# A change to a kernel

A Trainium2 kernel in raw Bass. Each change is traced through the code before it is run; then its result is given, and at the end why.

## The kernel

This version passes the check below. Parts that the changes do not touch are left out, as marked.

~~~python
from contextlib import ExitStack
import numpy as np
import concourse.bass as bass
from concourse import mybir
ALU = mybir.AluOpType
ACT = mybir.ActivationFunctionType
AX = mybir.AxisListType
F32 = mybir.dt.float32
BF16 = mybir.dt.bfloat16
F16 = mybir.dt.float16
I32 = mybir.dt.int32
I16 = mybir.dt.int16
U32 = mybir.dt.uint32
P = 128
# ... lines 15 to 26 left out
class Steps:
    def __init__(self, eng, sem):
        self.eng, self.sem, self.n, self.i, self.per, self.start = eng, sem, 0, None, 0, 0
# ... lines 30 to 35 left out
    def put(self, ins):
        ins.then_inc(self.sem, 1)
        self.n += 1
        return self.n
    def need(self, n=None):
        n = self.n if n is None else n
        self.eng.wait_ge(self.sem, n if self.i is None else self.i * self.per + n)
# ... lines 43 to 45 left out
def two_layers_kernel(nc, x, itok, ctxT, ctxO, mask, w_redT, wgT, W1, b1, W2, b2,
                      WqT, bq, WkT, bk, WvT, bv, bvc, WoT, bo, gate_w, up_w, down_w, s_in, s_in_down, out):
    NT, D = x.shape
    NB, S = ctxT.shape[1], ctxT.shape[3]
    DC = D // P
    E1 = NB
# ... lines 52 to 56 left out
    JS = P // NB
    JU = JS // 2
    PU = P // 2
    NCH = -(-((S + E1 * (JU - 1)) // JU) // 2)
    NCH = -(-NCH // 2) * 2
    NG = -(-NCH // 4)
    NIX = 4 * NG + 8
# ... lines 64 to 81 left out
    XB = NB + 1
# ... lines 83 to 87 left out
    with es:
        def sb(name, shape, dt=F32, stack=es):
            return stack.enter_context(nc.sbuf_tensor(name, shape, dt))
        def sem(name):
            return es.enter_context(nc.semaphore(name))
        def sem2(name):
            return [sem(f"{name}{h}") for h in range(2)]
        bank = [es.enter_context(nc.psum_tensor(f"bank{i}", [P, 512], F32)) for i in range(2)]
        quad = es.enter_context(nc.psum_tensor("quad", [P, 4, 512], F32))
        bank += [quad[:, i] for i in range(4)]
        bank += [es.enter_context(nc.psum_tensor(f"bank{i}", [P, 512], F32)) for i in range(6, 8)]
        ident = sb("ident", [P, P])
        identb = sb("identb", [P, P], BF16)
        ones = sb("ones", [P, P])
        before = sb("before", [P, P])
        iota_c = sb("iota_c", [P, P])
        iota_r = sb("iota_r", [P, 1])
        iota_ri = sb("iota_ri", [P, 1], I32)
        onesb = sb("onesb", [P, P], BF16)
        beforeb = sb("beforeb", [P, P], BF16)
        jslot = sb("jslot", [P, JS, NB])
# ... lines 109 to 114 left out
        CW = S + 2 * E2
# ... lines 116 to 126 left out
        maskS = sb("maskS", [P, 2, S])
# ... lines 128 to 130 left out
        boundc = sb("boundc", [P, 5])
        boundm = sb("boundm", [10, 1])
        mrow = sb("mrow", [P, 3, 2])
        flag = sb("flag", [1, 1], I32)
        ea = ExitStack()
        W1s = sb("W1s", [P, E2, DC, H2], F32, ea)
        W2s = sb("W2s", [P, E2, HC2, D], F32, ea)
        b1s = sb("b1s", [P, E2, H2], F32, ea)
        b2s = sb("b2s", [P, E2, D], F32, ea)
        itoki = sb("itoki", [P, 2], I32, ea)
        itf = sb("itf", [P, 2], F32, ea)
        neg = sb("neg", [P, 2], F32, ea)
        ohs = sb("ohs", [P, 2, E1], F32, ea)
        chki = sb("chki", [E1, 1], I32, ea)
        chkf = sb("chkf", [E1, 1], F32, ea)
        chkb = sb("chkb", [E1, P], F32, ea)
        cse = sb("cse", [P, 2, E1], F32, ea)
        posq = sb("posq", [P, 2, E1], F32, ea)
        pos1 = sb("pos1", [P, 2], F32, ea)
        pos1i = sb("pos1i", [P, 4], I32, ea)
        pos1f = sb("pos1f", [P, 4], F32, ea)
        sp1 = sb("sp1", [P, 2], F32, ea)
        lmat = sb("lmat", [P, 2, P], F32, ea)
        rmat = sb("rmat", [P, 2, NIX], F32, ea)
        pm16i = sb("pm16i", [P, 1], I32, ea)
        pmS = sb("pmS", [P, 1], F32, ea)
        valid = sb("valid", [P, NIX], F32, ea)
        inv = sb("inv", [P, NIX], F32, ea)
        idxf = sb("idxf", [P, NIX], F32, ea)
        idxu = sb("idxu", [P, NIX], U32, ea)
        nid1 = sb("nid1", [P, NIX], F32, ea)
        ecmp = W2s[0:1, E2 - 2:E2].rearrange("p e c d -> p (e c d)")[:, 0:2 * NIX * E1].rearrange("p (n e) -> p n e", e=E1)
        ecf = sb("ecf", [1, 2 * NIX], F32, ea)
        eci = sb("eci", [1, 2 * NIX], I32, ea)
        wredT_s = sb("wredT_s", [GR, D], F32, ea)
        wgT_s = sb("wgT_s", [GR, E2], F32, ea)
        wg2 = sb("wg2", [GR, E2], F32, ea)
        rnorm = sb("rnorm", [P, 2, E2], F32, ea)
        NXG = 4
        wmean = sb("wmean", [GR, 2], F32, ea)
        gwp = sb("gwp", [P, DC, 32], F32, ea)
        xg = [sb(f"xg{h}", [P, 4, D], F32, ea) for h in range(NXG)]
        bcmp = sb("bcmp", [1, 2, NSX, E2], F32, ea)
        row = [sb(f"row{h}", [P, 4, ROWW], F32, ea) for h in range(3)]
        xn0 = sb("xn0", [P, 4, D], F32, ea)
        xts = sb("xts", [P, 2, 4, DC, P], F32, ea)
        xt = xts[:, 0]
        bst = sb("bst", [P, 2, 4, 6], F32, ea)
        mv = sb("mv", [P, 3, 4, 2], F32, ea)
        rs = sb("rs", [P, 2, 4], F32, ea)
        nmr = sb("nmr", [P, 2, 4], F32, ea)
        lgt = sb("lgt", [P, 4, 2 * E2], F32, ea)
        ohb = sb("ohb", [P, 4, E2], BF16, ea)
        m8 = sb("m8", [P, 4, 8], F32, ea)
        i8 = sb("i8", [P, 4, 8], U32, ea)
        amf = sb("amf", [P, 4], F32, ea)
        oh = sb("oh", [P, 4, E2], F32, ea)
        cnt = sb("cnt", [P, E2], F32, ea)
        pq = sb("pq", [P, 4, E2], F32, ea)
        pf = sb("pf", [P, 4], F32, ea)
        pi = sb("pi", [P, 3, 4], U32, ea)
        zi = sb("zi", [1, E2], I32, ea)
        nck = sb("nck", [P, 4, E2], F32, ea)
        ncki = sb("ncki", [P, E2], I32, ea)
        bt = sb("bt", [1, 4, NSX], F32, ea)
        b_row = sb("b_row", [1, NSX], I32, ea)
        b_exp = sb("b_exp", [1, NSX], I32, ea)
        hid = sb("hid", [P, 4, H2], F32, ea)
        xz = [hid[:].rearrange("p u h -> p (u h)").rearrange("p (u z c t) -> p u z c t", u=4, z=2, c=DC),
              xts[:].rearrange("p k u c t -> p (k u c t)").rearrange("p (u z c t) -> p u z c t", u=4, z=2, c=DC)]
        ctxN = W1s[:].rearrange("p e c h -> p (e c h)").rearrange("p (e c d) -> p e c d", e=NB, c=DC)
        hidT = sb("hidT", [P, 2, HC2, P], F32, ea)
        gexT = hidT[:].rearrange("p k c t -> p k (c t)")
        lmx = sb("lmx", [P, 4], F32, ea)
        dl = sb("dl", [P, 4, E2], F32, ea)
        th = sb("th", [P, 4, E2], F32, ea)
        num = sb("num", [P, 4, E2], F32, ea)
        den = sb("den", [P, 4, E2], F32, ea)
        sco = sb("sco", [P, 4, 4], F32, ea)
        niF = sb("niF", [P, 2, 4], F32, ea)
        niU = sb("niU", [P, 3, 4], U32, ea)
        oT = xts[:, 1].rearrange("p u c t -> p u (c t)")
        ea.close()
        ec = ExitStack()
        X2 = sb("X2", [P, NXT, XW], F32, ec)
        st2 = sb("st2", [P, NXT, 6], F32, ec)
        mv2 = sb("mv2", [P, NXT, 2], F32, ec)
        sd2 = sb("sd2", [P, NXT], F32, ec)
        rs2 = sb("rs2", [P, NXT], F32, ec)
        nm2 = sb("nm2", [P, NXT], F32, ec)
        gmx = sb("gmx", [P, 12], F32, ec)
        gT = sb("gT", [P, DC, FF], BF16, ec)
        uT = sb("uT", [P, DC, FF], BF16, ec)
        dT = sb("dT", [P, FT, D], BF16, ec)
        ec2 = ExitStack()
        wq = sb("wq", [P, 3 * FT * D], BF16, ec2)
        wblk = sb("wblk", [P, 6, NWB], F32, ec2)
        wt = sb("wt", [P, 3 * FT * D // SLOTS], F32, ec2)
        wb1 = sb("wb1", [P, 3 * FT * D // SLOTS], F16, ec2)
        xn3 = sb("xn3", [P, 2, D], F32, ec2)
        xt3 = sb("xt3", [P, DC, S], F32, ec2)
        ctxo = sb("ctxo", [P, D], F32, ec2)
        ctxoT = sb("ctxoT", [P, DC, P], F32, ec2)
        fo = sb("fo", [P, 2, D], F32, ec2)
        ec2.close()
        NQ = 2 * FF
        hh = [sb(f"hh{h}", [P, NQ], F32, ec) for h in range(2)]
        hf = sb("hf", [P, 2 * NQ], F16, ec)
        hq = [sb(f"hq{h}", [P, NQ], BF16, ec) for h in range(2)]
        sb("room", [P, 384], F32, ec)
        wblkb = sb("wblkb", [P, NWB], BF16, ec)
        rsum = sb("rsum", [P, NH], F32, ec)
        xqT = sb("xqT", [P, 4, DC, P], BF16, ec)
        sb("gap", [P, 176], F32, ec)
        wraw = sb("wraw", [P, 3, FT * D], F32, ec)
# ... lines 246 to 248 left out
        cb = sb("cb", [P, DC, S], F32, eg)
        QT = sb("QT", [P, DC, S], F32, eg)
        KB = sb("KB", [P, DC, HG * S], F32, eg)
        V = sb("V", [P, 2, NH * VW], F32, eg)
        sm = sb("sm", [P, 2, 4, S], F32, eg)
# ... lines 254 to 259 left out
        nQT = [sb(f"nQT{h}", [P, DC, S], F32, en) for h in range(2)]
        nKB = [sb(f"nKB{h}", [P, DC, 2 * KW], F32, en) for h in range(2)]
        own2 = sb("own2", [P, 2], F32, en)
        nVB = [sb(f"nVB{h}", [P, NH // 2, 2 * VW], F32, en) for h in range(2)]
        nS = [sb(f"nS{h}", [P, NH, KW], F32, en) for h in range(2)]
        nM = [sb(f"nM{h}", [P, NH], F32, en) for h in range(2)]
        nC = [sb(f"nC{h}", [P, D], F32, en) for h in range(2)]
        nPT = [sb(f"nPT{h}", [P, 4, 2 * P], F32, en) for h in range(2)]
        en.close()
        sil = sb("sil", [P, 2, FF], F32, ec)
        hqT = sb("hqT", [P, 2, FT, P], BF16, ec)
        yo = sb("yo", [P, 2, 2, D], F32, ec)
        ec.close()
        row_parts = [slice(1, 3), slice(3, 9), slice(9, NTILE + 1)]
        done_parts = [slice(1, 9), slice(9, NTILE - 3), slice(NTILE - 3, NTILE + 1)]
        spare = ctxs[:].rearrange("p e c s -> p (e c s)")
        def carve(o, n, dt):
            return spare[:, o:o + n].bitcast(dt)
        NBX, NBH = 4 * D // BLOCK, 2 * NQ // BLOCK
        absx = [carve(0, 2 * D, BF16), carve(7424, 2 * D, BF16)]
        absh = carve(512, NQ, BF16)
        x4s = [x4[:].rearrange("p u d -> p (u d)"), spare[:, 6400:6400 + 4 * D]]
        xb = [carve(7936, 2 * D, BF16), carve(8448, 2 * D, BF16)]
        hb = wraw[:, 0, :].bitcast(BF16)
        halfx = [carve(4352, 256, BF16), carve(4608, 128, BF16), carve(4736, 64, BF16)]
        halfh = [carve(2560, 1024, BF16), carve(3584, 512, BF16), carve(4096, 256, BF16)]
        big, sc16 = carve(4800, 160, BF16), carve(4960, 160, F16)
        sc32, scb = carve(5120, 320, F32), carve(5440, 160, BF16)
        xf = carve(5600, 2 * D, F16)
        inv16 = carve(6112, 160, F16)
        def top(a):
            return a.bitcast(BF16).rearrange("p (n t) -> p n t", t=2)[:, :, 1]
        scored, turned = quad[:, :, 0:2 * P], quad[:, :, 2 * P:4 * P]
        s_const, s_itok, s_w, s_gatew, s_zero0 = sem("s_const"), sem("s_itok"), sem("s_w"), sem("s_gatew"), sem("s_zero0")
# ... lines 294 to 299 stand in the diff
        s_cen, s_gw, s_gwc, s_get, s_gex, s_eci, s_wm, s_wp = [
            sem(n) for n in ("s_cen", "s_gw", "s_gwc", "s_get", "s_gex", "s_eci", "s_wm", "s_wp")]
        s_mm, s_x1, s_oh, s_rk, s_pos = sem("s_mm"), sem("s_x1"), sem("s_oh"), sem("s_rk"), sem("s_pos")
        s_ziv, s_zd, s_btab = sem("s_ziv"), sem("s_zd"), sem("s_btab")
        s_ld, s_sc2 = [[sem(f"{n}{k}") for k in range(3)] for n in ("s_ld", "s_sc2")]
        s_dl, s_th, s_xb, s_tb, s_xtb = sem("s_dl"), sem("s_th"), sem("s_xb"), sem("s_tb"), sem("s_xtb")
        s_h1, s_hb, s_ge, s_ht, s_hte, s_o, s_ot, s_x2 = (sem("s_h1"), sem("s_hb"), sem("s_ge"), sem("s_ht"), sem("s_hte"),
                                                          sem("s_o"), sem("s_ot"), sem("s_x2"))
        s_bdone = sem("s_bdone")
        s_rsc, s_rb, s_rbt = sem("s_rsc"), sem("s_rb"), sem("s_rbt")
        s_idle = sem("s_idle")
        s_cw, s_kbz = sem("s_cw"), sem("s_kbz")
        s_cx = [sem(f"s_cx{k}") for k in range(3)]
        s_csd = sem("s_csd")
        s_cb, s_cxn, s_ct, s_cxt, s_ck, s_cke, s_cq, s_cqe, s_cv, s_cve = [
            sem(n) for n in ("s_cb", "s_cxn", "s_ct", "s_cxt", "s_ck", "s_cke", "s_cq", "s_cqe", "s_cv", "s_cve")]
        s_S, s_sub, s_exp, s_pT, s_pTe, s_pv, s_cn, s_cT, s_cTe, s_wo, s_fin = [
            sem(n) for n in ("s_S", "s_sub", "s_exp", "s_pT", "s_pTe", "s_pv", "s_cn", "s_cT", "s_cTe", "s_wo", "s_fin")]
        s_add = sem("s_add")
        s_cdone = sem("s_cdone")
        s_wr = sem("s_wr")
        s_ctx, s_bnd, s_bndT, s_flag, s_vg, s_vn = [sem(n) for n in ("s_ctx", "s_bnd", "s_bndT", "s_flag", "s_vg", "s_vn")]
        n_cb, n_xn, n_ct, n_xt, n_kv, n_kb, n_q, n_qe = [sem(n) for n in ("n_cb", "n_xn", "n_ct", "n_xt", "n_kv", "n_kb", "n_q", "n_qe")]
        n_kc, n_va, n_bo = s_cke, s_cve, s_wo
        n_S, n_add, n_fo, n_sub, n_exp, n_pT, n_pTe, n_pv = [sem(n) for n in ("n_S", "n_add", "n_fo", "n_sub", "n_exp", "n_pT", "n_pTe", "n_pv")]
        n_cn, n_cT, n_cTe, n_wo, n_fin = [sem(n) for n in ("n_cn", "n_cT", "n_cTe", "n_wo", "n_fin")]
        s_wl, s_wq, s_wT, s_wTe = [sem(n) for n in ("s_wl", "s_wq", "s_wT", "s_wTe")]
        s_dst, s_dsd, s_xq, s_xqT, s_xqe, s_gm, s_um, s_sil, s_hq, s_hT, s_hTe, s_dn, s_y = [
            sem(n) for n in ("s_dst", "s_dsd", "s_xq", "s_xqT", "s_xqe", "s_gm", "s_um", "s_sil", "s_hq", "s_hT", "s_hTe",
                             "s_dn", "s_y")]
        s_h, s_gs, s_nm2, s_x4 = sem("s_h"), sem("s_gs"), sem("s_nm2"), sem("s_x4")
        s_ax, s_ah = sem("s_ax"), sem("s_ah")
        s_out = sem2("s_out")
# ... lines 333 to 338 stand in the diff
            def load_expert(e):
                sp.dma_start(W1s[:, bass.ds(e, 1)], W1[:, bass.ds(e, 1)]).then_inc(s_w, 16)
                sp.dma_start(W2s[:, bass.ds(e, 1)], W2[:, bass.ds(e, 1)]).then_inc(s_w, 16)
            sp.dma_start(itoki[:], itok).then_inc(s_itok, 16)
            sp.dma_start(wredT_s[:], w_redT).then_inc(s_gatew, 16)
            sp.dma_start(wgT_s[:], wgT).then_inc(s_gatew, 16)
            for b0 in range(0, NB, 4):
                sp.dma_start(ctxN[:, b0:b0 + 4], ctxO[:, b0:b0 + 4]).then_inc(s_ctn[b0 // 8], 16)
            for b0 in range(0, NB, 4):
                sp.dma_start(ctxs[:, b0:b0 + 4, :, 0:S], ctxT[:, b0:b0 + 4]).then_inc(s_ctx, 16)
            sp.wait_ge(s_const, N_CONST)
            sp.dma_start(rows_d[E2 * R2:E2 * R2 + P, :], zeros[:, 0:ROWW]).then_inc(s_zero0, 16)
            for k in range(NXG):
                sp.wait_ge(s_gath[k], 64)
            sp.dma_start(b1s[:], b1.rearrange("e h -> (e h)").partition_broadcast(P).rearrange("p (e h) -> p e h", e=E2)).then_inc(s_w, 16)
            sp.dma_start(b2s[:], b2.rearrange("e h -> (e h)").partition_broadcast(P).rearrange("p (e h) -> p e h", e=E2)).then_inc(s_w, 16)
            sp.dma_start(WqS[:], WqT).then_inc(s_cw, 16)
            sp.dma_start(WkS[:], WkT).then_inc(s_cw, 16)
            sp.dma_start(WvS[:], WvT).then_inc(s_cw, 16)
            sp.dma_start(WoS[:], WoT).then_inc(s_cw, 16)
            sp.dma_start(bqS[:], bq).then_inc(s_cw, 16)
            sp.dma_start(bkS[:], bk).then_inc(s_cw, 16)
            sp.dma_start(bvS[:], bv.partition_broadcast(P)).then_inc(s_cw, 16)
# ... lines 362 to 370 stand in the diff
                r = sp.value_load(zi[0:1, e:e + 1], min_val=0, max_val=E2 * R2)
                sp.dma_start(rows_d[bass.ds(r, P), :], zeros[:, 0:ROWW]).then_inc(s_zd, 16)
            sp.wait_ge(s_zero0, 16)
            sp.wait_ge(s_btab, 1)
            first = [sp.value_load(b_row[0:1, u:u + 1], min_val=0, max_val=E2 * R2) for u in range(2)]
            for k in range(3):
                sp.wait_ge(s_scat[k], 16 * sum(count1(g) for g in range(k, NG, 3)))
            sp.wait_ge(s_zd, 16 * E2)
            for u in range(2):
                sp.dma_start(row[0][:, u, :], rows_d[bass.ds(first[u], P), :]).then_inc(s_ld[0], 16)
            def load_group(g, h):
                for u in range(4):
                    r = sp.value_load(b_row[0:1, bass.ds(g * 4 + u, 1)], min_val=0, max_val=E2 * R2)
                    sp.dma_start(row[h][:, u, :], rows_d[bass.ds(r, P), :]).then_inc(s_ld[h], 16)
            for h in range(1, 3):
                load_group(h, h)
            for n, w in enumerate((gate_w, up_w, down_w)):
                sp.dma_start(wraw[:, n, :], w.rearrange("p t d -> p (t d)")).then_inc(s_wr, 16)
            with sp.Fori(0, NTR - 1) as i:
                for h in range(3):
                    sp.wait_ge(s_sc2[h], i * 64 + 64)
                    load_group(i * 3 + (h + 3), h)
            sp.wait_ge(s_sc2[0], 64 * NTR)
            load_group(NG2 - 1, 0)
            for h in range(3):
                sp.wait_ge(s_ld[h], 64 * NTR + (0 if h else 64))
                sp.wait_ge(s_sc2[h], 64 * NTR + (0 if h else 64))
            sp.wait_ge(s_bdone, 3)
            for t, n, k in [(0, 2, 0), (2, 2, 1), (4, 4, 1)] + [(t, 4, 2) for t in range(8, NTILE, 4)]:
                if t == 2:
                    sp.wait_ge(s_cx[0], 16)
# ... lines 402 to 412 left out
        def _(pool):
            st = Steps(pool, s_p)
            pool.iota(iota_c[:], pattern=[[1, P]], base=0, channel_multiplier=0,
                      allow_small_or_imprecise_dtypes=True).then_inc(s_const, 1)
            st.link(pool.memset(ones[:], 1.0))
            pool.affine_select(out=before[:], in_=ones[:], compare_op=ALU.is_gt, fill=0.0, base=0,
                               pattern=[[1, P]], channel_multiplier=-1).then_inc(s_const, 1)
            pool.iota(jslot[:], pattern=[[1, JS], [0, NB]], base=0, channel_multiplier=0,
                      allow_small_or_imprecise_dtypes=True).then_inc(s_const, 1)
            pool.iota(sp1[:], pattern=[[P, 2]], base=1, channel_multiplier=1,
                      allow_small_or_imprecise_dtypes=True).then_inc(s_const, 1)
            pool.iota(iota_ri[:], pattern=[[0, 1]], base=0, channel_multiplier=1).then_inc(s_const, 1)
            st.link(pool.memset(ident[:], 0.0))
            pool.affine_select(out=ident[:], in_=ident[:], compare_op=ALU.not_equal, fill=1.0, base=0,
                               pattern=[[-1, P]], channel_multiplier=1).then_inc(s_const, 1)
            pool.memset(epsc[:], EPS)
            pool.memset(tscr[:], 1.0)
            pool.memset(gwp[:], 0.0).then_inc(s_const, 1)
            pool.memset(zeros[:], 0.0).then_inc(s_const, 1)
            pool.iota(iota_r[:], pattern=[[0, 1]], base=0, channel_multiplier=1,
                      allow_small_or_imprecise_dtypes=True).then_inc(s_const, 1)
            pool.iota(region[:], pattern=[[R2, E2]], base=0, channel_multiplier=0,
                      allow_small_or_imprecise_dtypes=True).then_inc(s_const, 1)
            pool.wait_ge(s_const, 10)
            pool.tensor_copy(identb[:], ident[:])
            pool.tensor_copy(onesb[:], ones[:])
            pool.tensor_copy(beforeb[:], before[:]).then_inc(s_const, 1)
            st.link(pool.affine_select(out=ownh[:], in_=ones[:, 0:HG], compare_op=ALU.is_ge, fill=0.0, base=0,
                                       pattern=[[-HD, HG]], channel_multiplier=1))
            st.link(pool.affine_select(out=ownh[:], in_=ownh[:], compare_op=ALU.is_ge, fill=0.0, base=HD - 1,
                                       pattern=[[HD, HG]], channel_multiplier=-1))
            pool.memset(hid[:], 0.0)
            pool.memset(xts[:], 0.0)
# ... lines 446 to 452 stand in the diff
                pool.wait_ge(s_pos, g + 1)
                pool.sem_inc(s_idle, 1)
                for u in range(count1(g)):
                    pool.indirect_dma_start(rows_d, bass.IndirectOffsetOnAxis(ap=pi[:, g % 3, u:u + 1], axis=0),
                                            row[g % 3][:, u, :], None, bounds_check=E2 * R2 - 1,
                                            oob_is_err=False).then_inc(s_scat[g % 3], 16)
            pool.wait_ge(s_tab, 1)
            for g in range(NXG):
                gather(g)
            for g in range(NG):
                if g:
                    scatter(g - 1)
                if g + NXG < NG:
                    pool.wait_ge(s_x1, 2 * g + 2)
                    gather(g + NXG)
            scatter(NG - 1)
            def rows_biased(g, h):
                pool.wait_ge(s_xb, g * 4 + 4)
                pool.wait_ge(s_rsc, g + 1)
                for u in range(4):
                    ex = pool.value_load(b_exp[0:1, bass.ds(g * 4 + u, 1)], min_val=0, max_val=E2 - 1)
                    if u == 0:
                        pool.sem_inc(s_idle, 1)
                    ins = pool.tensor_tensor(oT[:, u, :], b2s[:, bass.ds(ex, 1), :].rearrange("p o s -> p (o s)"),
                                             sco[:, 1 + h, u:u + 1].broadcast_to([P, D]), ALU.mult)
                ins.then_inc(s_rbt, 1)
                pool.wait_ge(s_rbt, g + 1)
                pool.sem_inc(s_idle, 1)
                pool.tensor_tensor(row[h][:, :, 0:D], oT, row[h][:, :, 0:D], ALU.add).then_inc(s_rb, 1)
            def rows_back(g, h, us=range(4)):
                for u in us:
# ... lines 484 to 499 left out
            narrow = pool.value_load(flag[0:1, 0:1], min_val=0, max_val=1)
# ... lines 501 to 518 left out
            with pool.If(narrow == 1):
                def context(b):
                    pool.tensor_copy(nCB[:], ctxs[:, bass.ds(b, 2), :, S - KW:S].rearrange("p b c s -> p c b s")).then_inc(n_cb, 1)
# ... lines 522 to 551 left out
                for b in range(NB - 4, NB + 1):
                    batch(b)
            with pool.Else():
                pool.sem_inc(s_cv, 1)
                with pool.Fori(0, NB) as b:
                    pool.wait_ge(s_cv, b + 1)
                    pool.tensor_copy(cb[:], ctxs[:, bass.ds(b, 1), :, 0:S].rearrange("p o c s -> p (o c) s")).then_inc(s_cb, 1)
                pool.wait_ge(s_cv, NB + 1)
# ... lines 560 to 563 left out
        def _(act):
# ... lines 565 to 569 left out
            for c in range(DC):
                ins = act.copy(ctxs[:, 0:NB, c, S:S + E2], gwp[:, c, 0:E2].unsqueeze(1).broadcast_to([P, NB, E2]))
# ... lines 572 to 575 left out
            def evacuate(g):
                for p in range(count1(g) // 2):
# ... lines 578 to 586 left out
            def normalised(g):
                act.wait_ge(s_nmr, g + 1)
                for u in range(count1(g)):
                    ins = act.activation(xn0[:, u, :], xg[g % NXG][:, u, :], ACT.Identity, bias=nmr[:, g % 2, u:u + 1],
# ... lines 591 to 598 left out
            for g in range(NG):
                if g + 1 < NG:
                    evacuate(g + 1)
                if g + 2 < NG:
# ... lines 603 to 606 left out
            for e in range(1, E2, 2):
                r = act.value_load(zi[0:1, e:e + 1], min_val=0, max_val=E2 * R2)
# ... lines 609 to 612 left out
            first = [act.value_load(b_row[0:1, u:u + 1], min_val=0, max_val=E2 * R2) for u in range(2, 4)]
            for k in range(3):
                act.wait_ge(s_scat[k], 16 * sum(count1(g) for g in range(k, NG, 3)))
# ... lines 616 to 683 left out
            narrow = act.value_load(flag[0:1, 0:1], min_val=0, max_val=1)
            with act.If(narrow == 1):
# ... lines 686 to 694 left out
                def queries_out(bt, h):
                    act.wait_ge(n_q, bt + 1)
                    for c in range(DC):
                        ins = act.activation(nQT[h][:, c, :], bank[6][:, c * S:(c + 1) * S], ACT.Identity,
# ... lines 699 to 726 left out
                def batch(b, h, first=False, k=None, p=None, rows=False, last=False, end=False):
# ... lines 728 to 741 left out
                    if not last and not end:
                        queries_out(b + 1, 1 - h)
                        if b is not NB - 2:
# ... lines 745 to 765 left out
                    if not last and not end and b is not NB - 2:
# ... lines 767 to 798 left out
                batch(NB - 3, 1)
                batch(NB - 2, 0)
                batch(NB - 1, 1, last=True)
                batch(NB, 0, end=True)
                done_roots(2)
            with act.Else():
                rows_roots(1)
                rows_roots(2)
                with act.Fori(0, NB) as b:
                    act.wait_ge(s_ct, b + 1)
                    act.copy(xt3[:].rearrange("p c s -> p (c s)"), bank[0][:]).then_inc(s_cxt, 1)
                    for c in range(DC):
                        act.wait_ge(s_cq, b * DC + (c + 1))
                        act.activation(QT[:, c, :], bank[1 + c % 2][:, 0:S], ACT.Identity, bias=bq4[:, c:c + 1],
# ... lines 813 to 823 left out
                act.wait_ge(s_fin, 2 * NB)
# ... lines 825 to 897 left out
                hidden_out(NGR - 1, u)
        @block.tensor
        def _(pe):
            pe.wait_ge(s_const, 2)
            pe.wait_ge(s_dv0, 1)
            pe.matmul(bank[0][:, 0:E1], before[:], ohs[:, 0, :], start=True, stop=True)
            pe.matmul(bank[0][:, E1:2 * E1], before[:], ohs[:, 1, :], start=True, stop=False)
            pe.matmul(bank[0][:, E1:2 * E1], ones[:], ohs[:, 0, :], start=False, stop=True)
            for c in range(2):
                ins = pe.matmul(bank[1][0:E1, 0:1], ohs[:, c, :], ones[:, 0:1], start=c == 0, stop=c == 1)
            ins.then_inc(s_pe0, 1)
            pe.wait_ge(s_cen, 1)
            pe.matmul(bank[7][:, 0:E2], ones[0:GR, :], wg2[:], start=True, stop=True).then_inc(s_pe0, 1)
            pe.wait_ge(s_dv0, 2)
            pe.matmul(bank[2][:, 0:E1], chkb[:], before[0:E1, 0:E1], start=True, stop=True)
            pe.matmul(bank[2][:, E1:2 * E1], chkb[:], before[0:E1, 0:E1], start=True, stop=False)
            pe.wait_ge(s_const, 6)
            pe.matmul(bank[2][:, E1:2 * E1], chkb[:], ident[0:E1, 0:E1], start=False, stop=True).then_inc(s_pe0, 1)
            for c in range(DC):
                ins = pe.matmul(bank[6][:, c * E2:(c + 1) * E2], wredT_s[:, c * P:(c + 1) * P], wgT_s[:], start=True, stop=True)
            ins.then_inc(s_pe0, 1)
            pe.wait_ge(s_dv0, 3)
            for c in range(2):
                ins = pe.matmul(bank[3][:, 0:NIX], lmat[:, c, :], rmat[:, c, :], start=c == 0, stop=c == 1)
            ins.then_inc(s_pe0, 1)
            pe.wait_ge(s_gw, 1)
            for b in range(2):
                pe.wait_ge(s_ctn[b], 32)
                for c in range(DC):
                    for j in range(4):
                        e = 8 * b + 2 * j
# ... lines 929 to 934 stand in the diff
                    ins = pe.transpose(bank[6 + b][:, n * P:(n + 1) * P], gexT[:, b, n * P:(n + 1) * P], ident[:])
                ins.then_inc(s_pe0, 1)
            pe.wait_ge(s_const, N_CONST)
            pe.wait_ge(s_eci, 1)
            pe.wait_ge(s_ctx, 16 * (NB // 4))
            pe.wait_ge(s_gwc, 1)
            pe.wait_ge(s_gex, 1)
            def turn(g):
                for p in range(count1(g) // 2):
                    pe.wait_ge(s_xn, g * 2 + (p + 1))
                    for u in range(2):
                        for c in range(DC):
                            ins = pe.transpose(bank[p][:, (u * DC + c) * P:(u * DC + c + 1) * P],
                                               xn0[:, 2 * p + u, c * P:(c + 1) * P], ident[:])
                    ins.then_inc(s_t, 1)
            def products(g, p):
                if g:
                    pe.wait_ge(s_x1, (g - 1) * 2 + (p + 1))
                for u in (2 * p, 2 * p + 1):
                    for z in range(2):
                        ex = pe.value_load(eci[0:1, (g * 4 + u) * 2 + z:(g * 4 + u) * 2 + z + 1], min_val=0, max_val=E1 - 1)
                        for c in range(DC):
                            ins = pe.matmul(quad[:, u, 0:CW], xz[g % 2][:, u, z, c, :],
                                            ctxs[:, bass.ds(ex, 1), c, :].rearrange("p o s -> p (o s)"),
                                            start=z + c == 0, stop=z + c == DC)
                ins.then_inc(s_mm, 1)
            def ranks(g):
                pe.wait_ge(s_oh, g + 1)
                for u in range(count1(g)):
                    for v in range(u + 1):
                        pe.matmul(bank[7][:, u * E2:(u + 1) * E2], (beforeb if v == u else onesb)[:], ohb[:, v, :],
                                  start=v == 0, stop=v == u)
                for v in range(count1(g)):
                    ins = pe.matmul(bank[7][:, 4 * E2:5 * E2], onesb[:], ohb[:, v, :], start=v == 0, stop=v == count1(g) - 1)
                ins.then_inc(s_rk, 1)
            turn(0)
            for g in range(NG):
                pe.wait_ge(s_xt, g * 2 + count1(g) // 2)
                products(g, 0)
                if g + 1 < NG:
                    turn(g + 1)
                if count1(g) > 2:
# ... lines 977 to 979 left out
            ranks(NG - 1)
            pe.wait_ge(s_w, 16 * (2 * E2 + 2))
            def rows_in(g):
                pe.wait_ge(s_xb, g * 4 + 4)
                for p in range(2):
                    for u in range(2):
                        for c in range(DC):
                            ins = pe.transpose(bank[p][:, (u * DC + c) * P:(u * DC + c + 1) * P],
                                               xn0[:, 2 * p + u, c * P:(c + 1) * P], ident[:])
                    ins.then_inc(s_tb, 1)
            def experts(g, last=False):
                def expert(u):
                    return pe.value_load(b_exp[0:1, bass.ds(g * 4 + u, 1)], min_val=0, max_val=E2 - 1)
# ... lines 993 to 1002 left out
                def turn_hidden(u):
                    pe.wait_ge(s_ge, g * 4 + (u + 1))
                    for c in range(HC2):
                        ins = pe.transpose(bank[4 + u % 2][:, c * P:(c + 1) * P], hid[:, u, c * P:(c + 1) * P], ident[:])
# ... lines 1007 to 1039 left out
            pe.transpose(bank[6][0:10, 0:P], bound[:], ident[:]).then_inc(s_bndT, 1)
            pe.wait_ge(s_bnd, 2)
            pe.transpose(bank[6][:, P:P + 10], boundm[:].broadcast_to([10, P]), ident[0:10, 0:10]).then_inc(s_bndT, 1)
            pe.wait_ge(s_flag, 1)
            narrow = pe.value_load(flag[0:1, 0:1], min_val=0, max_val=1)
# ... lines 1045 to 1056 left out
            with pe.If(narrow == 1):
                def rows_in(bt, first=False):
# ... lines 1059 to 1061 left out
                    for q in range(2):
                        for c in range(DC):
                            ins = pe.transpose(bank[6][:, c * S + q * P:c * S + (q + 1) * P], xn3[:, q, c * P:(c + 1) * P], ident[:])
# ... lines 1065 to 1077 left out
                def queries(bt):
                    pe.wait_ge(n_xt, bt + 1)
                    for n in range(DC):
                        for c in range(DC):
                            ins = pe.matmul(bank[6][:, n * S:(n + 1) * S], WqS[:, c, n * P:(n + 1) * P], xt3[:, c, :],
# ... lines 1083 to 1099 left out
                def probs_in(b, q, last=False):
                    pe.wait_ge(n_exp, b * 2 + (q + 1))
                    pe.wait_ge(n_add, b * 2 + (q + 1 if last else q + 2))
                    for c in range(DC):
                        for k in range(4):
                            ins = pe.transpose(turned[:, k, c * P:(c + 1) * P],
                                               nS[q][:, 4 * k + 2 * c:4 * k + 2 * c + 2, :].rearrange("p h s -> p (h s)"), ident[:])
# ... lines 1107 to 1121 left out
                def project_turn(b, q):
                    pe.wait_ge(n_cn, b * 2 + (q + 1))
                    pe.wait_ge(n_fo, b * 2 + (q + 1))
                    for k in range(DC):
                        ins = pe.transpose(bank[0][:, k * P:(k + 1) * P], nC[q][:, k * P:(k + 1) * P], ident[:])
# ... lines 1127 to 1132 left out
                def batch(b, h, first=False, p=None, last=False, end=False):
# ... lines 1134 to 1142 left out
                    if last:
                        pe.wait_ge(n_va, NB)
# ... lines 1145 to 1157 left out
                    if not last and not end and b is not NB - 2:
# ... lines 1159 to 1180 left out
                with pe.Fori(0, NB // 2 - 2) as i:
                    batch(i * 2 + 1, 1)
                    batch(i * 2 + 2, 0, p=i + 2)
                batch(NB - 3, 1)
                batch(NB - 2, 0)
                batch(NB - 1, 1, last=True)
                batch(NB, 0, end=True)
                pe.wait_ge(n_fin, 2 * NB)
            with pe.Else():
                with pe.Fori(0, NB) as b:
                    for q in range(2):
                        pe.wait_ge(s_cxn, b * 2 + (q + 1))
                        for c in range(DC):
                            ins = pe.transpose(bank[0][:, c * S + q * P:c * S + (q + 1) * P], xn3[:, q, c * P:(c + 1) * P], ident[:])
                    ins.then_inc(s_ct, 1)
                    pe.wait_ge(s_cb, b + 1)
                    for n in range(DC):
                        for c in range(DC):
                            ins = pe.matmul(bank[1 + n][:, 0:S], WkS[:, c, n * P:(n + 1) * P], cb[:, c, :],
# ... lines 1200 to 1207 left out
                    for n in range(DC):
                        pe.wait_ge(s_cke, b * DC + (n + 1))
                        for c in range(DC):
                            ins = pe.matmul(bank[1 + n][:, 0:S], WqS[:, c, n * P:(n + 1) * P], xt3[:, c, :],
# ... lines 1212 to 1226 left out
                    for j in range(2 * NC4):
# ... lines 1228 to 1231 left out
                        for m in range(4):
                            for k in range(2):
                                n = 2 * m + k
                                ins = pe.transpose(bank[5 + n // 4][:, (n % 4) * P:(n % 4 + 1) * P],
                                                   sm[:, j % 2, m, k * P:(k + 1) * P], ident[:])
# ... lines 1237 to 1246 left out
                        if c == NC4 - 1:
                            pe.wait_ge(s_cn, b * 2 + (q + 1))
                            for k in range(DC):
                                ins = pe.transpose(bank[0][:, k * P:(k + 1) * P], ctxo[:, k * P:(k + 1) * P], ident[:])
# ... lines 1251 to 1255 left out
                pe.wait_ge(s_fin, 2 * NB)
# ... lines 1257 to 1327 left out
        def _(v):
# ... lines 1329 to 1355 left out
            st.link(ts(pm16i[:], iota_ri[:], NB - 1, None, ALU.bitwise_and))
            st.link(v.tensor_copy(pmS[:], pm16i[:]))
            st.link(ts(pmS[:], pmS[:], float(S), -1.0, ALU.mult, ALU.add))
# ... lines 1359 to 1361 left out
                                           bank[0][:, 0:2 * E1].rearrange("p (c e) -> p c e", c=2), ALU.mult, ALU.add))
            st.link(tt(posq[:], posq[:], ohs[:], ALU.mult))
            st.link(red(pos1[:], posq[:], AX.X, ALU.add))
            st.link(v.tensor_copy(pos1i[:, 0:2], pos1[:]))
            st.link(ts(pos1i[:, 2:4], pos1i[:, 0:2], JS - 1, None, ALU.bitwise_and))
            st.link(ts(pos1i[:, 0:2], pos1i[:, 0:2], JS.bit_length() - 1, None, ALU.logical_shift_right))
            st.link(v.tensor_copy(pos1f[:], pos1i[:]))
            for c in range(2):
                ts(lmat[:, c, :], jslot[:].rearrange("p j b -> p (j b)"), pos1f[:, 2 + c:3 + c], sp1[:, c:c + 1],
                   ALU.is_equal, ALU.mult)
                ins = ts(rmat[:, c, :], iota_c[:, 0:NIX], pos1f[:, c:c + 1], None, ALU.is_equal)
            ins.then_inc(s_dv0, 1)
            v.wait_ge(s_sq0, 1)
            st.link(ts(rnorm[:, 0, :], rnorm[:, 0, :], 1e-4, None, ALU.max))
            st.link(v.reciprocal(rnorm[:, 1, :], rnorm[:, 0, :]))
            v.wait_ge(s_pe0, 4)
            v.wait_ge(s_const, 7)
            st.need()
            tt(gwp[:, :, 0:E2], bank[6][:, 0:DC * E2].rearrange("p (c e) -> p c e", c=DC), bm(rnorm[:, 1, :], DC),
               ALU.mult).then_inc(s_gw, 1)
            v.wait_ge(s_pe0, 5)
            st.link(ts(idxf[:], bank[3][:, 0:NIX], 1.0, pmS[:, 0:1], ALU.max, ALU.add))
            v.tensor_copy(idxu[:], idxf[:]).then_inc(s_tab, 1)
            st.link(tt(ecmp, bc(iota_c[0:1, 0:2 * NIX], E1), bm(cse[0:1, 1, :], 2 * NIX), ALU.is_ge))
            st.link(red(ecf[:], ecmp, AX.X, ALU.add))
            ts(eci[:], ecf[:], float(E1 - 1), None, ALU.min).then_inc(s_eci, 1)
            st.link(ts(valid[:], bank[3][:, 0:NIX], 0.0, None, ALU.is_gt))
            st.link(ts(inv[:], valid[:], -FAR, FAR, ALU.mult, ALU.add))
            ts(nid1[:], idxf[:], 1.0, None, ALU.add)
            v.wait_ge(s_const, 10)
# ... lines 1392 to 1397 stand in the diff
                    ins = v.tensor_copy(ctxs[:, 8 * b + q:8 * b + q + 7:2, :, S + E2:CW],
                                        bank[6 + b][:, 2 * q * P:(2 * q + 2) * P]
# ... lines 1400 to 1406 stand in the diff
                v.sem_inc(s_idle, 1)
                for u in range(count1(g)):
                    ins = v.bn_aggr(mv[:, g % 3, u, :], bst[:, 0, u, :])
                ins.then_inc(s_st[0], 1)
            def inverses(g):
                v.wait_ge(s_sd[0], g + 1)
                st.link(v.reciprocal(rs[:, g % 2, :], mv[:, g % 3, :, 1]))
                v.scalar_tensor_tensor(nmr[:, g % 2, :], mv[:, g % 3, :, 0], -1.0, rs[:, g % 2, :],
                                       ALU.mult, ALU.mult).then_inc(s_nmr, 1)
            def sums(g, p):
                R = row[g % 3]
                v.wait_ge(s_mm, g * 2 + (p + 1))
                tt(R[:, 2 * p:2 * p + 2, 0:D], xg[g % NXG][:, 2 * p:2 * p + 2, :], quad[:, 2 * p:2 * p + 2, 0:D], ALU.add)
                v.tensor_copy(lgt[:, 2 * p:2 * p + 2, :], quad[:, 2 * p:2 * p + 2, S:CW]).then_inc(s_x1, 1)
            def row_stats(g):
                R, m = row[g % 3], count1(g)
                v.wait_ge(s_x1, g * 2 + m // 2)
                for u in range(m):
                    ins = v.bn_stats(bst[:, 1, u, :], R[:, u, 0:D])
                st.link(ins)
                v.sem_inc(s_idle, 1)
                for u in range(m):
                    ins = v.bn_aggr(R[:, u, C_MR:C_MR + 2], bst[:, 1, u, :])
                ins.then_inc(s_st[1], 1)
                v.tensor_copy(R[:, 0:m, C_ID], nid1[:, 4 * g:4 * g + m])
                st.link(tt(lgt[:, 0:m, 0:E2], lgt[:, 0:m, 0:E2], bc(mv[:, g % 3, 0:m, 1], E2), ALU.mult))
                st.link(tt(lgt[:, 0:m, 0:E2], lgt[:, 0:m, 0:E2], lgt[:, 0:m, E2:2 * E2], ALU.add))
            def choice(g):
                R, m = row[g % 3], count1(g)
                v.wait_ge(s_sd[1], g + 1)
# ... lines 1437 to 1449 left out
            def places(g):
                m = count1(g)
# ... lines 1452 to 1461 left out
            for g in range(NG):
# ... lines 1463 to 1465 left out
                if g + 2 < NG:
                    stats1(g + 2)
                    inverses(g + 2)
                if count1(g) > 2:
                    sums(g, 1)
                if g == NG - 1:
                    places(g - 1)
                row_stats(g)
                if 0 < g < NG - 1:
                    places(g - 1)
                choice(g)
            places(NG - 1)
            v.wait_ge(s_pos, NG)
# ... lines 1479 to 1502 left out
            for n, a in enumerate((WqS[:], WkS[:])):
                red(bound[:, n:n + 1], a, AX.XY, ALU.max, apply_absolute_value=True)
            for n, a in enumerate((bqS[:], bkS[:])):
                red(bound[:, 3 + n:4 + n], a, AX.X, ALU.max, apply_absolute_value=True)
            red(bound[:, 5:6], maskS[:], AX.XY, ALU.max, apply_absolute_value=True)
            red(mrow[:, 0, :], maskS[:, :, 0:S - KW], AX.X, ALU.max)
            st.link(red(mrow[:, 1, :], maskS[:, :, S - KW:S], AX.X, ALU.max))
# ... lines 1510 to 1533 left out
            def context_size(k, n, to=None):
                red(boundc[:, bass.ds(k, 1)] if to is None else boundc[:, to:to + 1],
                    ctxs[:, bass.ds(k * n, n), :, 0:S].rearrange("p b c s -> p (b c) s"), AX.XY, ALU.max,
# ... lines 1537 to 1546 left out
            def experts(g, h, i, last=False):
                def expert(u):
                    return v.value_load(b_exp[0:1, bass.ds(g * 4 + u, 1)], min_val=0, max_val=E2 - 1)
# ... lines 1550 to 1619 left out
            narrow = v.value_load(flag[0:1, 0:1], min_val=0, max_val=1)
# ... lines 1621 to 1694 left out
            def weight_rounding(steps):
                steps.need()
                steps.link(ts(e8.bitcast(I32), amax.bitcast(I32), 0x7F800000, None, ALU.bitwise_and))
# ... lines 1698 to 1735 left out
            with v.If(narrow == 1):
# ... lines 1737 to 1741 left out
                def masked(b, q):
                    v.wait_ge(n_S, b * 2 + (q + 1))
                    tt(nS[q][:].rearrange("p (k m) s -> p k m s", k=4), scored.rearrange("p k (m s) -> p k m s", m=4),
                       maskS[:, q, S - KW:S].unsqueeze(1).unsqueeze(1).broadcast_to([P, 4, 4, KW]), ALU.add).then_inc(n_add, 1)
# ... lines 1746 to 1806 left out
                batch(NB - 2, 0, NB // 2 - 1)
                b = NB - 1
# ... lines 1809 to 1831 left out
            with v.Else():
# ... lines 1833 to 1835 left out
                with v.Fori(0, NB) as b:
# ... lines 1837 to 1839 left out
                    for n in range(DC):
                        v.wait_ge(s_ck, b * DC + (n + 1))
                        v.scalar_tensor_tensor(KB[:, n, :].rearrange("p (h s) -> p h s", h=HG), bm(bank[1 + n][:, 0:S], HG),
                                               bkS[:, n:n + 1], bc(ownh[:], S), ALU.add, ALU.mult).then_inc(s_cke, 1)
# ... lines 1844 to 1847 left out
                    for j in range(2 * NC4):
# ... lines 1849 to 1858 left out
                        tt(sm[:, j % 2], sm[:, j % 2], bc(nm[:, j % 2, :], S), ALU.subtract).then_inc(s_sub, 1)
# ... lines 1860 to 1868 left out
                    stg.leave(NB)
# ... lines 1870 to 1875 left out
                v.wait_ge(s_fin, 2 * NB)
# ... lines 1877 to 1957 left out
def kernel(x, itok_S_0_31, ctx_1024, mask_1x1xSxS2_fk1, L0_ffn_w_red, L0_ffn_wg, L0_ffn_W1, L0_ffn_b1, L0_ffn_W2,
# ... lines 1959 to 1964 left out
    B, S, D = x.shape
# ... lines 1966 to 1984 left out
    arrays = {
        "x": c(A(x).reshape(B * S, D)),
        "itok": c(A(itok_S_0_31).reshape(S // P, P).T),
        "ctxT": c(A(ctx_1024).transpose(2, 0, 1).reshape(D // P, P, B, S).transpose(1, 2, 0, 3)),
        "ctxO": c(A(ctx_1024).reshape(B, S // P, P, D).transpose(2, 0, 1, 3)),
        "mask": c(A(mask_1x1xSxS2_fk1).reshape(S // P, P, S).transpose(1, 0, 2)),
# ... lines 1991 to 2014 left out
    args.append(nc.dram_tensor("out", (B * S, D), F32, kind="ExternalOutput").ap())
    two_layers_kernel(nc, *args)
    r = run_bass_kernel_spmd(nc, [{f"in_{k}": a for k, a in arrays.items()}], core_ids=[0])
    out = np.empty((B * S, D), np.float32)
    out[:, feat] = r.results[0]["out"]
    return out.reshape(B, S, D)
~~~

## The check

Each version is built for the chip and then run in the instruction-level simulator with its race detector on. The run must end, and the outputs must be finite and agree with the reference within bounds. A version can fail by a data race, a semaphore race, a deadlock, NaN or inf, wrong values, a read of memory that it has not written, or a refusal by the build. The simulator fills memory that was never written with NaN and refuses most reads of bytes that still belong to an earlier tile.

## Change 1, to the kernel above

~~~diff
--- before.py
+++ after.py
@@ -162,6 +162,7 @@
         ecmp = W2s[0:1, E2 - 2:E2].rearrange("p e c d -> p (e c d)")[:, 0:2 * NIX * E1].rearrange("p (n e) -> p n e", e=E1)
         ecf = sb("ecf", [1, 2 * NIX], F32, ea)
         eci = sb("eci", [1, 2 * NIX], I32, ea)
+        slot = sb("slot", [1, 4 * JS * NIX // 4], I32, ea)
         wredT_s = sb("wredT_s", [GR, D], F32, ea)
         wgT_s = sb("wgT_s", [GR, E2], F32, ea)
         wg2 = sb("wg2", [GR, E2], F32, ea)
@@ -294,6 +295,8 @@
         s_v, s_p = sem("s_v"), sem("s_p")
         s_pe0, s_dv0, s_sq0 = sem("s_pe0"), sem("s_dv0"), sem("s_sq0")
         s_tab, s_ctn = sem("s_tab"), sem2("s_ctn")
+        s_slt, s_slot = sem("s_slt"), sem("s_slot")
+        s_gsp = [sem(f"s_gsp{k}") for k in range(NXG)]
         s_gath, s_scat = [[sem(f"{n}{k}") for k in range(m)] for n, m in (("s_gath", NXG), ("s_scat", 3))]
         s_st, s_sd = sem2("s_st"), sem2("s_sd")
         s_nmr, s_xn, s_t, s_xt = sem("s_nmr"), sem("s_xn"), sem("s_t"), sem("s_xt")
@@ -333,6 +336,11 @@
         N_CONST = 12
         def count1(g):
             return min(4, NCH - 4 * g)
+        def by_pool(g):
+            return 2 if NXG <= g < NG else count1(g)
+        def by_sync(g):
+            return count1(g) - by_pool(g)
+        SYNC = [(g, u) for g in range(NG) for u in range(by_pool(g), count1(g))]
         block = es.enter_context(nc.Block())
         @block.sync
         def _(sp):
@@ -362,9 +370,21 @@
             sp.dma_start(boS[:], bo.partition_broadcast(P)).then_inc(s_cw, 16)
             sp.dma_start(bvcS[:], bvc).then_inc(s_cw, 16)
             sp.dma_start(maskS[:], mask).then_inc(s_cw, 16)
+            x3 = x.rearrange("(b s) d -> b s d", s=S)
+            def gather(g, u):
+                n = SYNC.index((g, u)) * JS
+                _, at = nc.values_load_multi_w_load_instructions(slot[0:1, n:n + JS], engines=[mybir.EngineType.SP],
+                                                                 min_val=0, max_val=S - 1)
+                for j in range(JS):
+                    sp.dma_start(xg[g % NXG][NB * j:NB * j + NB, u, :],
+                                 x3[:, bass.ds(at[j], 1), :].rearrange("b o d -> b (o d)")).then_inc(s_gsp[g % NXG], 16)
             sp.wait_ge(s_pe0, 7)
+            sp.wait_ge(s_slot, 1)
             for e in range(E2):
                 sp.wait_ge(s_x1, 2 * e + 2)
+                if e + NXG < NG:
+                    for u in range(by_pool(e + NXG), count1(e + NXG)):
+                        gather(e + NXG, u)
                 load_expert(e)
             sp.wait_ge(s_ziv, 1)
             for e in range(0, E2, 2):
@@ -446,7 +466,7 @@
             pool.memset(ctxs[:, NB:XB], 0.0).then_inc(s_const, 1)
             def gather(g):
                 pool.sem_inc(s_idle, 1)
-                for u in range(count1(g)):
+                for u in range(by_pool(g)):
                     pool.indirect_dma_start(xg[g % NXG][:, u, :], None, x,
                                             bass.IndirectOffsetOnAxis(ap=idxu[:, 4 * g + u:4 * g + u + 1], axis=0)).then_inc(s_gath[g % NXG], 16)
             def scatter(g):
@@ -929,6 +949,11 @@
                         ins = pe.matmul(bank[4 + b][32 * j:32 * j + 32, :], gwp[:, c, :], ctxN[:, e:e + 2, c, :],
                                         start=c == 0, stop=c == DC - 1)
                 ins.then_inc(s_pe0, 1)
+            pe.wait_ge(s_tab, 1)
+            for n, (g, u) in enumerate(SYNC):
+                ins = pe.matmul(bank[3][0:1, P + n * JS:P + (n + 1) * JS], idxf[:, 4 * g + u:4 * g + u + 1], ident[:, 0:P:NB],
+                                start=True, stop=True)
+            ins.then_inc(s_slt, 1)
             for b in range(2):
                 pe.wait_ge(s_get, b + 1)
                 for n in range(4):
@@ -1392,6 +1417,8 @@
             v.tensor_copy(cnt[:], region[:])
             for k in range(3):
                 st.link(v.memset(row[k][:, :, C_ID:ROWW], 0.0))
+            v.wait_ge(s_slt, 1)
+            v.tensor_copy(slot[:, 0:JS * len(SYNC)], bank[3][0:1, P:P + JS * len(SYNC)]).then_inc(s_slot, 1)
             for b in range(2):
                 v.wait_ge(s_pe0, b + 8)
                 for q in range(2):
@@ -1400,7 +1427,9 @@
                                         .rearrange("p (c j e) -> p j c e", c=DC, e=32)[..., 0:E2])
             ins.then_inc(s_gex, 1)
             def stats1(g):
-                v.wait_ge(s_gath[g % NXG], 64 * (g // NXG) + 16 * count1(g))
+                v.wait_ge(s_gath[g % NXG], 16 * sum(by_pool(k) for k in range(g % NXG, g + 1, NXG)))
+                if by_sync(g):
+                    v.wait_ge(s_gsp[g % NXG], 16 * JS * sum(by_sync(k) for k in range(g % NXG, g + 1, NXG)))
                 for u in range(count1(g)):
                     ins = v.bn_stats(bst[:, 0, u, :], xg[g % NXG][:, u, :])
                 st.link(ins)
~~~

### Trace

1. Hunks in order.
 - New SBUF `slot` [1, 4*JS*NIX//4] I32 in stack `ea`.
 - New semaphores `s_slt`, `s_slot`, `s_gsp[0..3]`.
 - New helpers `by_pool`, `by_sync` and list `SYNC`.
 - SP: `x3`, a `gather(g, u)` with register loads from `slot`, DMAs into `xg`, and a wait on `s_slot`.
 - Pool: `gather` runs over `by_pool(g)` instead of `count1(g)`.
 - PE: waits `s_tab`, then writes matmuls into `bank[3][0:1, P...]` and increments `s_slt`.
 - DVE: waits `s_slt`, copies bank 3 to `slot`, increments `s_slot`.
 - DVE `stats1`: new counts on `s_gath`, plus a wait on `s_gsp`.

2. Sizes. `s_ctn[b]` waits 32 from DMAs of four batches, so NB=16 and JS=8. S=256 and D=256 give DC=2. NCH is 76/2=38, NG=10, NIX=48. The `ctxN` and `xz` views give H2=512 and E2=8. `count1` is 4 for g=0..8 and 2 for g=9. `by_pool` is 4 for g=0..3 and 2 for g=4..9; `by_sync` is 2 for g=4..8 and 0 for g=9. `SYNC` has 10 entries, so 80 slots are used of 384. PSUM columns 128..207 fit in the 512 of one bank.

3. Are the gathered rows the right ones? `idxf` is max(bank3,1) plus (p mod 16)*256-1. `lmat` is built from `jslot` flattened as (j b), so p=16j+b and all b of one j hold one token. `ident[:, 0:P:NB]` selects p=16j, where b=0, and gives the token s_j in 0..255. The DMA reads `x3[:, s_j, :]`, a [16, 256] block, into partitions 16j..16j+15, which equals rows b*256+s_j. The values match those of the indirect gather.

4. Are the operands ready? `idxf` is linked before the copy that increments `s_tab`, and PE waits `s_tab` 1. `ident` is the sixth `s_const` increment, and PE waited for 6 before. Both matmul operands are fp32 in SBUF and the output is fp32 in PSUM. `slot` is first written by the DVE copy, and SP waits `s_slot` 1 before its loads.

5. Counts in `stats1`. g=0: 16*4=64. g=4: 16*(4+2)=96, and `s_gsp[0]` 16*8*2=256. g=8: 128 and 512. g=9: k=1,5,9 gives 4+2+2, so 128, and no `s_gsp` wait. SP's older wait of 64 on each `s_gath[k]` still holds because groups 0..3 use four DMAs. Each wait takes the full total, and the next batch on that semaphore is issued only after `s_x1` passes this group, so no later increment can fill an earlier count.

6. Reuse of `xg`. SP at e waits `s_x1` 2e+2, then gathers group e+4. e=0 waits 2 and overwrites `xg[0]` rows u=2,3; `sums(0,1)` was their last reader. e=4 waits 10 before group 8. e=5 gathers group 9, whose range is empty. E2=8 reaches every group. Pool writes only u=0,1 there, so the two writers are disjoint.

7. Deadlock? PE raises `s_pe0` to 5, then 6 and 7 in the b loop, waits `s_tab` (raised by DVE after `s_pe0` 5), then raises `s_slt`. DVE waits `s_slt` before `s_pe0` 8. SP waits `s_pe0` 7 and `s_slot` after issuing the `ctxN` loads that PE needs. The chain has no cycle. Group 4 is gathered on `s_x1` 2 and wanted by `stats1(4)` in trip g=2, which also resolves.

8. Space and overlay. `slot` costs 1536 B per partition and shifts the `ea` tensors after it. SP loads `wraw` while expert rows are still in use. Estimated offsets put it after `b2s`, over the small tables, `xg` and `bcmp`; the shift moves `row` upward, away from it. The full total cannot be formed, since several shapes and the `es` tensors are left out, so a space refusal stays possible. The printed semaphores number roughly 150.

9. Who else uses bank 3 near the new matmuls? DVE runs `ts(idxf[:], bank[3][:, 0:NIX], ...)`, then `v.tensor_copy(idxu[:], idxf[:]).then_inc(s_tab, 1)`, then `ecmp`, `ecf`, `eci`, and only then `ts(valid[:], bank[3][:, 0:NIX], 0.0, None, ALU.is_gt)`. PE's gate is `pe.wait_ge(s_tab, 1)`, raised before that second read. Its other waits after its own earlier bank 3 matmuls are `s_gw` 1, raised earlier still, and `s_ctn`, raised by DMAs. None follows the `valid` read.

10. Does the opposite direction order them? DVE's `v.wait_ge(s_slt, 1)` stands after `valid`, so it does not hold the read back until the matmuls are done. The two are unordered both ways. The bytes differ (columns 0..47 against 128..207), but partition 0 of bank 3 belongs to both. The Trainium skill's PSUM page says a TensorE write and a VectorE access to one bank and quadrant collide even in disjoint columns, and that guards must go by bank and quadrant.

11. Did the earlier code have this pair? The next PE write of bank 3 was `products` into `quad[:, 1]`, behind `pe.wait_ge(s_gex, 1)`, which DVE raises after `valid`. Elsewhere `probs_in` waits `n_add` at q+2 before writing `turned`, the half of a bank beside `scored`, beyond its own data's need. That is the bank-level guard absent here. In time, the 4 MiB of `ctxN` loads probably delay PE past `valid`, so a purely timed check might see nothing.

12. Remaining places. The later `slot` copy is ordered by `s_slt`, and `products` by `s_gex` after it. `start=True` clears only bits, so columns 0..47 keep their data for `valid`. Values therefore stay right.

13. Weighing. The data path, counts and reuse hold. The one missing order is the PE write of bank 3 against the DVE read for `valid`; a detector that goes by order at bank level will report it. Byte-level or timed detection would let it pass, and space is a smaller risk. The forecast is a PSUM bank conflict.

Verdict before the run: it fails with a data race (chance of passing: 39 in 100).

### Result

The version failed with a data race.

~~~text
PsumBankConflict: PSUM bank conflict (core 0): DVE READ(quad) and the earlier PE WRITE(quad) both use PSUM bank 3, partitions 0-31, and nothing orders them: the earlier instruction is PE instruction #32 and engine DVE is only synchronized with PE instructions through #13.
Prior Instruction I-4551 :  PE Matmult out=[dt.float32@quad_set+656:[[2048, 1], [1, 8]]] in=[dt.float32@ident_set:[[128, 128], [16, 8]], dt.float32@idxf_set+22:[[48, 128], [1, 1]]] start_tensor_calc=True stop_tensor_calc=True tile_size=(128, 32) tile_position=(0, 0) 
Current Instruction I-9311 : DVE TensorScalarPtr out=[dt.float32@valid_set:[[48, 128], [1, 48]]] in=[dt.float32@quad_set+512:[[2048, 128], [1, 48]], 0] op0=AluOpType.is_gt reverse0=False op1=AluOpType.bypass reverse1=False apply_transpose=False is_tensor_scalar_addr=False is_scalar_tensor_tensor=False is_tensor_tensor_scan=False negate_second_output=False  update:S[s_v]++1
~~~

## Trying a fix

Step 9 found it: the message's DVE read is `valid`, bank 3 from `quad_set+512`; PE #32 writes `quad_set+656` behind `s_tab` alone. The repair can put `valid` before that increment. Moving the read needs no new semaphore; other printed bank 3 accesses are ordered.

~~~diff
--- before.py
+++ after.py
@@ -1407,9 +1407,9 @@
             v.wait_ge(s_pe0, 5)
             st.link(ts(idxf[:], bank[3][:, 0:NIX], 1.0, pmS[:, 0:1], ALU.max, ALU.add))
+            st.link(ts(valid[:], bank[3][:, 0:NIX], 0.0, None, ALU.is_gt))
             v.tensor_copy(idxu[:], idxf[:]).then_inc(s_tab, 1)
             st.link(tt(ecmp, bc(iota_c[0:1, 0:2 * NIX], E1), bm(cse[0:1, 1, :], 2 * NIX), ALU.is_ge))
             st.link(red(ecf[:], ecmp, AX.X, ALU.add))
             ts(eci[:], ecf[:], float(E1 - 1), None, ALU.min).then_inc(s_eci, 1)
-            st.link(ts(valid[:], bank[3][:, 0:NIX], 0.0, None, ALU.is_gt))
             st.link(ts(inv[:], valid[:], -FAR, FAR, ALU.mult, ALU.add))
             ts(nid1[:], idxf[:], 1.0, None, ALU.add)
~~~

Both early DVE reads of bank 3 now precede the `s_tab` increment that PE waits for, and the `slot` copy still waits for `s_slt`. The matrix inputs and all DMA counts stay as they were, and the move adds no circular wait. The remaining risk is a fault hidden behind the first: the `slot` allocation shifts overlays whose guards are partly left out, and the register-addressed loads into `xg` are new. A pass is more likely. Chance of passing: 84 in 100.

The patched version failed with a data race.

~~~text
RaceCondition: Single-core race (core 0)
WRITE(own2) without proper synchronization with prior op READ(row2) that updates s_sc22 to 192, but this WRITE only waited on s_sc22 >= 128. The prior op is SDMA packets on SWDGE queue 0 (qPoolDynamic) engines 0,1,2,3,4,5,6,7,8,9,10,11,12,13,14,15 (#101 on engine 0).
Prior Instruction I-2520 :  PL DMACopy out=[dt.float32@x_after_ffn_set:[[258, 4096], [1, 258]]] in=[dt.float32@row2_set+804:[[1072, 128], [1, 258]], dt.uint32@niU_set+11:[[12, 128], [1, 1]], R[Pool_val_4095_2518]] queue=qPoolDynamic mode=Copy oob_is_err=False cce_op=AluOpType.bypass single_packet=False ant_dge_precooked=False  update:S[s_sc22]+=16
Current Instruction I-10867 : DVE TensorReduce out=[dt.float32@own2_set:[[2, 128], [1, 2]]] in=[dt.float32@ownh_set:[[8, 128], [1, 2], [2, 4]]] op=AluOpType.add axis=AxisListType.X  update:S[s_vn]++1
~~~

### A second try, on top of the first

The first fault is gone; a second one, hidden by it, now shows. A DVE reduce writes `own2` over bytes that a `row2` scatter still reads. That DMA's update takes `s_sc22` to 192, while the write waited for 128 only. The DMA source is `row2_set+804`, the fourth 268-word row. Change 1 allocates `slot` before `row`, with 4\*8\*48//4 = 384 words, so each later `ea` tensor moves up 1536 bytes. `own2` belongs to `en` and stays put, so `row2` likely came to lie over it. Step 8 noted the shift but judged it harmless. The repair can restore the layout. `W2s[E2 - 2:E2]` has 2048 words, `ecmp` takes 1536, and the last 128 hold the 80 needed. SP overwrites them only in `load_expert(7)`, after its final `slot` loads at e=4.

~~~diff
--- before.py
+++ after.py
@@ -163,5 +163,5 @@
         ecf = sb("ecf", [1, 2 * NIX], F32, ea)
         eci = sb("eci", [1, 2 * NIX], I32, ea)
-        slot = sb("slot", [1, 4 * JS * NIX // 4], I32, ea)
+        slot = W2s[0:1, E2 - 1].rearrange("p c d -> p (c d)")[:, HC2 * D - P:HC2 * D].bitcast(I32)
         wredT_s = sb("wredT_s", [GR, D], F32, ea)
         wgT_s = sb("wgT_s", [GR, E2], F32, ea)
~~~

With no new allocation every tensor returns to its offset in the passing kernel, so `row2` and `own2` lie as before. The `slot` words miss `ecmp`, and SP reads them before it issues the load of expert 7 over them. The new risks are a build refusal of the bitcast view in the register loads and a further fault in the split gathers. Neither has a sign in the messages, so a pass is likely. Chance of passing: 86 in 100.

The patched version passed the check.

The run confirms the two edits together on the simulator's order check; the patched version was not run on a chip. The patch cures both faults and keeps the split gather. The move also adds an order: all that waits for `s_tab`, the Pool gathers included, now also waits for the `valid` read. A PE wait on a new increment after `valid` would spare them. The first try's "behind `s_tab` alone" is false: `s_gw` and `s_ctn` also gate PE, though neither follows `valid`. The second try's "likely" rests on left-out sizes; the pass fits it.

## Why change 1 failed

For bank 3 the deciding rule is that of the Trainium skill's PSUM page: guard by bank and quadrant, since disjoint columns do not excuse a pair. Before the change the next PE write of that bank was `products`, behind `pe.wait_ge(s_gex, 1)`, which DVE raises after `valid`.

The second fault has its own rule. Tensors of different stacks may take the same SBUF bytes, so the waits before a later tensor's first write suit the layout they were written for. A new allocation in the middle of `ea` moves the tensors behind it and not those of `ec` and `en`. A DMA still reading a moved tensor is then covered by a wait for its completion count, and that wait was missing. In the kernel above, the layout spared `own2` that wait.

On trn2 a real overlap in bank 3 would raise `PSUM_COLLISION` and may corrupt the `valid` read. Whether the `ctxN` loads delay PE past it was not measured.

The trace in hindsight. The forecast named the first fault rightly. Steps 9 and 10 decided it.

The recounts in steps 2, 5 and 8 hold: SYNC has 10 entries in columns 128..207, `slot` takes 1536 B, and the `s_gath` totals for g=8 and g=9 are 128.

Step 8 weighed the shift against `wraw` and the total space only. The build settles that the space sufficed, but the second run showed that the shift itself made a race, at `own2`, which the trace never checked. Step 13, which counts space as the smaller risk, has no place for that fault.

Step 11's "probably delay PE past `valid`" was a guess about time. The first result settles that the checker goes by order at bank level, so disjoint columns and likely timing did not excuse the pair. Step 12's "Values therefore stay right" goes too far for the chip: that `start=True` keeps the data is true, but a read that collides with the matmuls may return wrong values, and nothing ordered them apart.

To carry over. When a change puts a new matmul output into unused columns of a PSUM bank, list every other engine's access to that bank and quadrant, and check that each one either is ordered before the matmul by something PE waits for, or itself waits for the matmul. A wait for the operand that PE needs is not enough by itself. When it also allocates a tensor in the middle of an overlaid stack, check every later tensor that moves against what lies over its new bytes, or place the data in bytes already free.
